# A change to a kernel

A Trainium2 kernel in raw Bass. Each change is traced through the code before it is run; then its result is given, and at the end why.

## The inputs

From the reference program:

~~~python
kernel_name = 'mk_decoder_preln_d1_seqx_r8_2789e7'
~~~

The reference program's inputs, by name, type and shape:

~~~text
x: float32 [32, 56, 128]
ctx_1024: float32 [32, 1500, 128]
L0_attn_Wq: float32 [128, 128]
L0_attn_Wk: float32 [128, 128]
L0_attn_Wv: float32 [128, 128]
L0_attn_Wo: float32 [128, 128]
L0_xattn_wq: float32 [128, 128]
L0_xattn_bq: float32 [128]
L0_xattn_wk: float32 [128, 128]
L0_xattn_bk: float32 [128]
L0_xattn_wv: float32 [128, 128]
L0_xattn_bv: float32 [128]
L0_xattn_wo: float32 [128, 128]
L0_xattn_bo: float32 [128]
L0_ffn_w_router: float32 [8, 128]
L0_ffn_w_gate: float32 [256, 128]
L0_ffn_w_down: float32 [8, 128, 256]
~~~

## The kernel

This version passes the check below. Parts that the changes do not touch are left out, as marked.

~~~python
from contextlib import ExitStack
import concourse.bass as bass
from concourse import mybir
F32 = mybir.dt.float32
F32R = mybir.dt.float32r
U32 = mybir.dt.uint32
ALU = mybir.AluOpType
ACT = mybir.ActivationFunctionType
AX = mybir.AxisListType
B, T, D, H, S = 32, 56, 128, 16, 1500
DH = D // H
NT = B // 2
HALF = 64
HT = H * T
KT, NK = 125, 12
NE, FH = 8, 256
CAPACITY = -(-B * T * 5 // (NE * 4))
KC, NKC = 500, 3
NG = HT // 128
HG = 4
VW = DH + 1
EPS = 1e-5
PACK = [("ident", 128), ("causal", T), ("mask_nat", H), ("mask_split", H), ("mask_stack", HG), ("mask_m", NG),
# ... lines 24 to 26 left out
PACK_AT = {}
PACK_N = 0
for _name, _width in PACK:
    PACK_AT[_name] = (PACK_N, PACK_N + _width)
    PACK_N += _width
def wait(eng, sem, value):
    if isinstance(value, int) and value <= 0:
        return
    eng.wait_ge(sem, value)
def mid(ap, n):
    return ap.unsqueeze(1).broadcast_to([ap.shape[0], n, ap.shape[1]])
def last(ap, n):
    return ap.unsqueeze(len(ap.shape)).broadcast_to([*ap.shape, n])
def layer_norm(nc, dve, x, work, stats, s, base):
    n = [base]
    def step(ins):
        n[0] += 1
        ins.then_inc(s["ln"], 1)
        dve.wait_ge(s["ln"], n[0])
# ... lines 46 to 49 left out
def build_self_attention(nc, x_dram, packed, ctxT, rot, pack, xres, oall, qh, cx, cosk, sink, kst, low, shared):
    with ExitStack() as ctx:
        sb = lambda name, shape, dt=F32: ctx.enter_context(nc.sbuf_tensor(name, shape, dt))
        sem = lambda name: ctx.enter_context(nc.semaphore("a_" + name))
        psum = lambda name, shape: ctx.enter_context(nc.psum_tensor("a_" + name, shape, F32))
        w = lambda name: pack[:, PACK_AT[name][0]:PACK_AT[name][1]]
        ident = w("ident")
        y_bank = psum("y_bank", [128, 512])
        prj_bank = psum("prj_bank", [128, 512])
        s_bank = psum("s_bank", [128, 2, 512])
        p_bank = psum("p_bank", [128, 2, 512])
        pv_bank = psum("pv_bank", [128, 512])
        out_bank = psum("out_bank", [128, 512])
        bn = sb("a_bn", [128, NT, 6])
        mv = sb("a_mv", [128, NT, 2])
        std = sb("a_std", [128, 3, NT])
# ... lines 66 to 75 left out
        oT = sb("a_oT", [128, 128])
        y2 = sb("a_y2", [128, NT, D])
        y2T = sb("a_y2T", [128, NT, 128])
        qa = sb("a_qa", [128, B, T])
        qb = sb("a_qb", [128, B, T])
        ql = low[:, :].rearrange("p (b t) -> p b t", t=T)
        names = ("pack_in v_zeroed pool_set zeroed x_in pads bn_done mv_done var_ready std_ready rstd_ready ytile_ready yT_mm yT_copied "
                 "prj_mm prj_copied v_mm v_copied kblk_ready s_mm masked max_ready shifted exp_done pT_mm pT_copied pv_mm "
                 "inv_ready on_ready oT_mm oT_copied out_mm x_added y2_ready y2T_mm y2T_copied q_mm q_biased q_cos "
                 "q_sin q_sum q_high q_low").split()
        s = {name: sem(name) for name in names}
        block = ctx.enter_context(nc.Block())
        def periods(eng, period):
            for p in range(-3, 2):
                period(p, p % 2)
            with eng.Fori(1, NT // 2 - 2) as it:
                for u in range(2):
                    period(2 * it + u, u)
            for p in range(NT - 4, NT + 1):
                period(p, p % 2)
        def has(p):
            return not isinstance(p, int) or 0 <= p < NT
        def tile(p):
            return bass.ds(p, 1) if not isinstance(p, int) else slice(p, p + 1)
        def high(act, c):
            rows = slice(8 * c, 8 * c + 8)
            act.wait_ge(s["q_sum"], c + 1)
            nc.scalar.activation(qh[:, rows, :].bitcast(F32R), qb[:, rows, :], ACT.Copy).then_inc(s["q_high"], 1)
        tail_banks = [s_bank[:, 0, :], s_bank[:, 1, :], p_bank[:, 0, :], p_bank[:, 1, :]]
        @block.sync
        def _(sp):
            sp.dma_start(pack[:, :], packed).then_inc(s["pack_in"], 16)
            xv = x_dram.rearrange("(i two) t d -> two t i d", two=2)
            sp.wait_ge(s["zeroed"], 2)
            sp.dma_start(xres[0:T, :, :], xv[0]).then_inc(s["x_in"], 16)
            sp.dma_start(xres[HALF:HALF + T, :, :], xv[1]).then_inc(s["x_in"], 16)
            sp.dma_start(cosk[:, :], rot[0]).then_inc(shared["rot_in"], 16)
            sp.dma_start(sink[:, :], rot[1]).then_inc(shared["rot_in"], 16)
            sp.dma_start(cx[:, 0, :], ctxT[0]).then_inc(shared["ctx_in0"], 16)
            sp.dma_start(cx[:, 1, :], ctxT[1]).then_inc(shared["ctx_in1"], 16)
        @block.gpsimd
        def _(pool):
            nc.gpsimd.memset(xres[:, NT // 2:NT, :], 0.0).then_inc(s["zeroed"], 1)
            nc.gpsimd.memset(att[:, :, :, :], 0.0).then_inc(s["pads"], 1)
            nc.gpsimd.memset(oall[:, :, :], 0.0).then_inc(s["pool_set"], 1)
            pool.wait_ge(s["pool_set"], 1)
            nc.gpsimd.memset(kst[96:128, :, :, :].bitcast(F32), 1.0).then_inc(s["pool_set"], 1)
            pool.wait_ge(s["pool_set"], 2)
            pool.wait_ge(s["pack_in"], 16)
            def period(p, u):
                q, b = p + 2, u % 2
                if has(q):
                    pool.wait_ge(s["prj_copied"], q + 1)
                    wait(pool, s["s_mm"], 2 * (q - 1))
                    for a in range(2):
                        kT = prj[:, b, 128 + HALF * a:128 + HALF * a + T]
                        nc.gpsimd.tensor_tensor(kblk[:, b, a, :, :], mid(kT, H), last(w("mask_nat"), T),
                                                ALU.mult).then_inc(s["kblk_ready"], 1)
            periods(pool, period)
            for c in range(4):
                rows = slice(8 * c, 8 * c + 8)
                pool.wait_ge(s["q_biased"], c + 1)
                nc.gpsimd.tensor_tensor(qb[:, rows, :], qa[:, rows, :], mid(w("cosq"), 8), ALU.mult)\
                    .then_inc(s["q_cos"], 1)
        @block.scalar
        def _(act):
            act.wait_ge(s["var_ready"], 1)
            nc.scalar.activation(std[:, 1, :], std[:, 0, :], ACT.Sqrt).then_inc(s["std_ready"], 1)
            def period(p, u):
                z, q, r, o = p + 3, p + 2, p + 1, p - 1
                b, other = u % 2, (u + 1) % 2
                if has(q):
                    act.wait_ge(s["prj_mm"], q + 1)
                    wait(act, s["s_mm"], 2 * (q - 1))
                    wait(act, s["kblk_ready"], 2 * (q - 1))
                    nc.scalar.activation(prj[:, b, :], prj_bank[:, 0:256], ACT.Copy).then_inc(s["prj_copied"], 1)
                if has(o):
                    act.wait_ge(s["oT_mm"], o + 1)
                    wait(act, s["out_mm"], o)
                    nc.scalar.activation(oT[:, :], out_bank[:, 0:128], ACT.Copy).then_inc(s["oT_copied"], 1)
                if has(z):
                    act.wait_ge(s["yT_mm"], z + 1)
                    wait(act, s["v_mm"], z - 1)
                    nc.scalar.activation(yT[:, other, :], y_bank[:, 0:128], ACT.Copy).then_inc(s["yT_copied"], 1)
                if has(p):
                    wait(act, s["pv_mm"], p)
                    for c in range(2):
                        act.wait_ge(s["pT_mm"], 2 * p + c + 1)
                        nc.scalar.activation(pT[:, 4 * c:4 * c + 4, :].rearrange("p h t -> p (h t)"),
                                             p_bank[:, c, :], ACT.Copy).then_inc(s["pT_copied"], 1)
                if has(r):
                    act.wait_ge(s["shifted"], r + 1)
                    a = att[:, other, :, 0:T]
                    nc.scalar.activation(a, a, ACT.Exp, scale=float(DH) ** -0.5).then_inc(s["exp_done"], 1)
                if has(q):
                    act.wait_ge(s["v_mm"], q + 1)
                    wait(act, s["pv_mm"], q - 1)
                    for a in range(2):
                        for odd in range(2):
                            ins = nc.scalar.activation(
                                vblk[HALF * odd:HALF * odd + T, b, a, :, odd, 0:DH],
                                y_bank[HALF * a:HALF * a + T, 128:256]
                                .rearrange("p (j two d) -> p j two d", two=2, d=DH)[:, :, odd, :], ACT.Copy)
                    ins.then_inc(s["v_copied"], 1)
            periods(act, period)
            act.wait_ge(s["var_ready"], 2)
            nc.scalar.activation(std[:, 1, :], std[:, 0, :], ACT.Sqrt).then_inc(s["std_ready"], 1)
            for c in range(4):
                act.wait_ge(s["y2T_mm"], c + 1)
                nc.scalar.activation(y2T[:, 4 * c:4 * c + 4, :].rearrange("p i t -> p (i t)"), tail_banks[c % 2],
                                     ACT.Copy).then_inc(s["y2T_copied"], 1)
                act.wait_ge(s["q_mm"], c + 1)
                nc.scalar.activation(qa[:, 8 * c:8 * c + 8, :],
                                     tail_banks[2 + c % 2].rearrange("p (b t) -> p b t", t=HALF)[:, :, 0:T],
                                     ACT.Identity, bias=w("bq")).then_inc(s["q_biased"], 1)
                if c > 0:
                    high(act, c - 1)
            high(act, 3)
        @block.tensor
        def _(pe):
            pe.wait_ge(s["pack_in"], 16)
            def period(p, u):
                z, q, r, o = p + 3, p + 2, p + 1, p - 1
                b, other = u % 2, (u + 1) % 2
                if has(q):
                    pe.wait_ge(s["yT_copied"], q + 1)
                    wait(pe, s["prj_copied"], q)
                    nc.tensor.matmul(prj_bank[:, 0:128], w("Wq"), yT[:, b, :], start=True, stop=True)
                    nc.tensor.matmul(prj_bank[:, 128:256], w("Wk"), yT[:, b, :], start=True, stop=True)\
                        .then_inc(s["prj_mm"], 1)
                if has(r):
                    if isinstance(r, int) and r == 0:
                        pe.wait_ge(s["pads"], 2)
                    wait(pe, s["masked"], r)
                    for hh in range(2):
                        for a in range(2):
                            if hh == 0:
                                pe.wait_ge(s["kblk_ready"], 2 * r + a + 1)
                            ins = nc.tensor.matmul(
                                s_bank[HALF * a:HALF * a + T, hh, 0:HT // 2],
                                prj[:, other, HALF * a:HALF * a + T],
                                kblk[:, other, a, 8 * hh:8 * hh + 8, :].rearrange("p h t -> p (h t)"),
                                start=True, stop=True)
                        ins.then_inc(s["s_mm"], 1)
                if has(q):
                    wait(pe, s["v_copied"], q)
                    nc.tensor.matmul(y_bank[:, 128:256], yT[:, b, :], w("Wv"), start=True, stop=True)\
                        .then_inc(s["v_mm"], 1)
                if has(o):
                    pe.wait_ge(s["on_ready"], o + 1)
                    wait(pe, s["x_added"], o)
                    nc.tensor.transpose(out_bank[:, 0:128], on[:, :], ident).then_inc(s["oT_mm"], 1)
                if has(z):
                    pe.wait_ge(s["ytile_ready"], z + 1)
                    wait(pe, s["yT_copied"], z)
                    nc.tensor.transpose(y_bank[:, 0:128], ytile[:, other, :], ident).then_inc(s["yT_mm"], 1)
                if has(p):
                    pe.wait_ge(s["exp_done"], p + 1)
                    wait(pe, s["pT_copied"], 2 * p)
                    for h in range(H // 2):
                        ins = nc.tensor.transpose(p_bank[:, h // 4, 128 * (h % 4):128 * (h % 4) + 128],
                                                  att[:, b, 2 * h:2 * h + 2, :].rearrange("p h t -> p (h t)"), ident)
                        if h % 4 == 3:
                            ins.then_inc(s["pT_mm"], 1)
                if has(o):
                    pe.wait_ge(s["oT_copied"], o + 1)
                    nc.tensor.matmul(out_bank[:, 128:256], oT[:, :], w("Wo"), start=True, stop=True)\
                        .then_inc(s["out_mm"], 1)
                if has(p):
                    pe.wait_ge(s["v_copied"], p + 1)
                    wait(pe, s["on_ready"], p)
                    for j in range(H // 2):
                        if j % 4 == 0:
                            pe.wait_ge(s["pT_copied"], 2 * p + j // 4 + 1)
                        for a in range(2):
                            ins = nc.tensor.matmul(pv_bank[HALF * a:HALF * a + T, 2 * VW * j:2 * VW * (j + 1)],
                                                   pT[:, j, HALF * a:HALF * a + T],
                                                   vblk[:, b, a, j, :, :].rearrange("p o d -> p (o d)"),
                                                   start=True, stop=True)
                    ins.then_inc(s["pv_mm"], 1)
            periods(pe, period)
            for c in range(4):
                pe.wait_ge(s["y2_ready"], c + 1)
                if c >= 2:
                    pe.wait_ge(s["y2T_copied"], c - 1)
                for j in range(4):
                    ins = nc.tensor.transpose(tail_banks[c % 2][:, 128 * j:128 * j + 128], y2[:, 4 * c + j, :], ident)
                ins.then_inc(s["y2T_mm"], 1)
                pe.wait_ge(s["y2T_copied"], c + 1)
                if c >= 2:
                    pe.wait_ge(s["q_biased"], c - 1)
                nc.tensor.matmul(tail_banks[2 + c % 2], w("xwq"),
                                 y2T[:, 4 * c:4 * c + 4, :].rearrange("p i t -> p (i t)"),
                                 start=True, stop=True).then_inc(s["q_mm"], 1)
        @block.vector
        def _(dve):
            nc.vector.memset(xres[:, 0:NT // 2, :], 0.0).then_inc(s["zeroed"], 1)
            nc.vector.memset(vblk[:, :, :, :, :, :], 0.0).then_inc(s["v_zeroed"], 1)
            dve.wait_ge(s["v_zeroed"], 1)
            for odd in range(2):
                nc.vector.memset(vblk[HALF * odd:HALF * odd + T, :, :, :, odd, DH:VW], 1.0)
            nc.vector.memset(s_bank[:, :, :], 0.0)
            pv = pv_bank[:, 0:H * VW].rearrange("p (j o d) -> p j o d", o=2, d=VW)
            nc.vector.memset(pv[:, :, :, 0:DH], 0.0)
            nc.vector.memset(pv[:, :, :, DH:VW], 1.0).then_inc(s["pads"], 1)
            def inverse_std(nth):
                dve.wait_ge(s["bn_done"], NT * nth)
                for i in range(NT):
                    ins = nc.vector.bn_aggr(mv[:, i, :], bn[:, i, :])
                ins.then_inc(s["mv_done"], 1)
                dve.wait_ge(s["mv_done"], nth)
                nc.vector.tensor_scalar(std[:, 0, :], mv[:, :, 1], EPS, None, ALU.add).then_inc(s["var_ready"], 1)
                dve.wait_ge(s["std_ready"], nth)
                nc.vector.reciprocal(std[:, 2, :], std[:, 1, :]).then_inc(s["rstd_ready"], 1)
                dve.wait_ge(s["rstd_ready"], nth)
            dve.wait_ge(s["x_in"], 32)
            for i in range(NT):
                nc.vector.bn_stats(bn[:, i, :], xres[:, i, :]).then_inc(s["bn_done"], 1)
            inverse_std(1)
            dve.wait_ge(s["pack_in"], 16)
            def normalise(out, i):
                flat = lambda ap: ap.rearrange("p i d -> p (i d)")
                return nc.vector.tensor_scalar(out, flat(xres[:, tile(i), :]), flat(mv[:, tile(i), 0:1]),
                                               std[:, 2, tile(i)], ALU.subtract, ALU.mult)
            def period(p, u):
                z, r, o = p + 3, p + 1, p - 1
                b, other = u % 2, (u + 1) % 2
                if has(o):
                    dve.wait_ge(s["pv_mm"], o + 1)
                    nc.vector.reciprocal(inv[:, :, :, :], pv[:, :, :, DH:VW]).then_inc(s["inv_ready"], 1)
                    dve.wait_ge(s["inv_ready"], o + 1)
                    wait(dve, s["oT_mm"], o)
                    nc.vector.tensor_tensor(on[:, :].rearrange("p (j o d) -> p j o d", o=2, d=DH),
                                            pv[:, :, :, 0:DH], inv[:, :, :, :].broadcast_to([128, H // 2, 2, DH]),
                                            ALU.mult).then_inc(s["on_ready"], 1)
                if has(z):
                    wait(dve, s["yT_mm"], z - 1)
                    normalise(ytile[:, other, :], z).then_inc(s["ytile_ready"], 1)
                if has(r):
                    wait(dve, s["pT_mm"], 2 * (r - 1))
                    a = att[:, other, :, 0:T]
                    if isinstance(r, int) and r == 0:
                        dve.wait_ge(s["pads"], 2)
                    for hh in range(2):
                        dve.wait_ge(s["s_mm"], 2 * r + hh + 1)
                        ins = nc.vector.tensor_tensor(
                            a[:, 8 * hh:8 * hh + 8, :], s_bank[:, hh, 0:HT // 2].rearrange("p (h t) -> p h t", t=T),
                            mid(w("causal"), 8), ALU.add)
                    ins.then_inc(s["masked"], 1)
                    dve.wait_ge(s["masked"], r + 1)
                    nc.vector.tensor_reduce(top[:, :], a, AX.X, ALU.max).then_inc(s["max_ready"], 1)
                    dve.wait_ge(s["max_ready"], r + 1)
                    nc.vector.tensor_tensor(a, a, last(top[:, :], T), ALU.subtract).then_inc(s["shifted"], 1)
                if has(o):
                    dve.wait_ge(s["out_mm"], o + 1)
                    x = xres[:, tile(o), :]
                    nc.vector.tensor_tensor(x, x, out_bank[:, 128:256].unsqueeze(1), ALU.add)\
                        .then_inc(s["x_added"], 1)
                    dve.wait_ge(s["x_added"], o + 1)
                    nc.vector.bn_stats(bn[:, tile(o), :].rearrange("p i n -> p (i n)"),
                                       x.rearrange("p i d -> p (i d)")).then_inc(s["bn_done"], 1)
            periods(dve, period)
            inverse_std(2)
            for i in range(NT):
                ins = normalise(y2[:, i, :], i)
                if i % 4 == 3:
                    ins.then_inc(s["y2_ready"], 1)
            sinq, lo, hi = w("sinq"), slice(0, 64), slice(64, 128)
            def low(c):
                rows = slice(8 * c, 8 * c + 8)
                dve.wait_ge(s["q_high"], c + 1)
                nc.vector.tensor_tensor(ql[:, rows, :], qb[:, rows, :], qh[:, rows, :], ALU.subtract)\
                    .then_inc(s["q_low"], 1)
            for c in range(4):
                rows = slice(8 * c, 8 * c + 8)
                dve.wait_ge(s["q_biased"], c + 1)
                nc.vector.tensor_tensor(ql[lo, rows, :], qa[hi, rows, :], mid(sinq[hi], 8), ALU.mult)
                nc.vector.tensor_tensor(ql[hi, rows, :], qa[lo, rows, :], mid(sinq[lo], 8), ALU.mult)\
                    .then_inc(s["q_sin"], 1)
                dve.wait_ge(s["q_sin"], c + 1)
                dve.wait_ge(s["q_cos"], c + 1)
                nc.vector.tensor_tensor(qb[:, rows, :], qb[:, rows, :], ql[:, rows, :], ALU.add)\
                    .then_inc(s["q_sum"], 1)
                if c > 0:
                    low(c - 1)
            low(3)
def build_cross_attention(nc, ctxT, pack, qh, q3, oall, cx, cosk, sink, kst, low, shared):
    with ExitStack() as ctx:
        sb = lambda name, shape, dt=F32: ctx.enter_context(nc.sbuf_tensor(name, shape, dt))
        sem = lambda name: ctx.enter_context(nc.semaphore("b_" + name))
        psum = lambda name, shape: ctx.enter_context(nc.psum_tensor("b_" + name, shape, F32))
        w = lambda name: pack[:, PACK_AT[name][0]:PACK_AT[name][1]]
# ... lines 368 to 393 left out
        KDMA = 16 * 24
        NS, NM = 2 * NK, NG * NKC
        block = ctx.enter_context(nc.Block())
        def periods(eng, period):
            for n in range(-2, 2):
                period(n, n % 2, n // 2)
            with eng.Fori(1, B // 2 - 1) as it:
                for u in range(2):
                    period(2 * it + u, u, it)
            for n in range(B - 2, B + 1):
                period(n, n % 2, n // 2)
        def has(n):
            return not isinstance(n, int) or 0 <= n < B
        def row(n):
            return bass.ds(n, 1) if not isinstance(n, int) else slice(n, n + 1)
        @block.sync
        def _(sp):
            for quad, src in enumerate((qh, qh, ql)):
                for half in range(2):
                    for g in range(4):
                        at = slice(64 * half + 16 * g, 64 * half + 16 * g + 16)
                        dst = slice(32 * quad + 16 * half, 32 * quad + 16 * half + 16)
                        sp.dma_start(q3[dst, g, :, :], src[at, :, :]).then_inc(s["q3_in"], 16)
            def period(n, u, it):
                m, o = n + 1, 1 - u
                if has(n + 3):
                    nxt = ctxT[n + 3] if isinstance(n, int) else \
                        ctxT[bass.ds(sp.snap(n + 3), 1)].rearrange("o p s -> (o p) s")
                made, used = 4 * m + 1, 3 * (m + 1)
                if not isinstance(n, int):
                    made, used = sp.snap(made), sp.snap(used)
                if has(m):
                    sp.wait_ge(s["qst_ready"], made)
                    for part_, dsts in (("h", (0, 64)), ("l", (32,))):
                        src = kh[:, o, :] if part_ == "h" else kl
                        for half in range(2):
                            for g in range(4):
                                at = slice(64 * half + 16 * g, 64 * half + 16 * g + 16)
                                for d in dsts:
                                    sp.dma_start(kst[d + 16 * half:d + 16 * half + 16, o, g, :].bitcast(F32),
                                                 src[at, :].bitcast(F32)).then_inc(kst_in[o], 16)
                if has(n + 3) and (not isinstance(n, int) or n >= -1):
                    sp.wait_ge(s["v_mm"], used)
                    sp.wait_ge(s["k_mm"], used)
                    sp.dma_start(cx[:, o, :], nxt).then_inc(ctx_in[o], 16)
            for n in range(-2, 2):
                period(n, n % 2, n // 2)
            with sp.Fori(1, B // 2 - 2) as it:
                for u in range(2):
                    period(2 * it + u, u, it)
            for n in range(B - 4, B):
                period(n, n % 2, n // 2)
        @block.gpsimd
        def _(pool):
            pool.wait_ge(s["rot_in"], 32)
            def block_queries(n, b):
                wait(pool, s["maxs_mm"], NM * (n - 1))
                nc.gpsimd.tensor_tensor(qblk[:, b, :].rearrange("p (h t) -> p h t", t=T),
                                        qh[:, row(n), :].broadcast_to([128, H, T]),
                                        last(w("mask_split"), T), ALU.mult).then_inc(s["qblk_ready"], 1)
            def period(n, u, it):
                m, k, o = n + 1, n + 2, 1 - u
                if has(m):
                    wait(pool, s["s_mm"], NS * (m - 1))
                    for g in range(4):
                        nc.gpsimd.tensor_tensor(
                            qst[0:96, o, HG * T * g:HG * T * (g + 1)].rearrange("p (h t) -> p h t", t=T),
                            q3[:, g, row(m), :].broadcast_to([96, HG, T]),
                            last(w("mask_stack")[0:96], T), ALU.mult).then_inc(s["qst_ready"], 1)
                if has(k):
                    wait(pool, s["kl_done"], k)
                    wait(pool, s["kh_done"], NKC * k)
                    for q in range(NKC):
                        at = slice(KC * q, KC * (q + 1))
                        pool.wait_ge(s["k_copied"], NKC * k + q + 1)
                        nc.gpsimd.tensor_tensor(kr[:, at], kb[:, at], cosk[:, at], ALU.mult)\
                            .then_inc(s["cos_done"], 1)
                        pool.wait_ge(s["cos_done"], NKC * k + q + 1)
                        pool.wait_ge(s["sin_done"], NKC * k + q + 1)
                        nc.gpsimd.tensor_tensor(kr[:, at], kr[:, at], ks[:, at], ALU.add).then_inc(s["k_sum"], 1)
                    block_queries(k, u)
                    pool.wait_ge(s["kh_done"], NKC * (k + 1))
                    wait(pool, kst_in[1 - u], KDMA * (it + u + 1))
                    if isinstance(k, int) and k == 0:
                        pool.wait_ge(s["q3_in"], 16 * 24)
                    nc.gpsimd.tensor_tensor(kl[:, :], kr[:, :], kh[:, u, :].bitcast(F32), ALU.subtract)\
                        .then_inc(s["kl_done"], 1)
            periods(pool, period)
        V_SLOT = {0: 0, 2: 1, 4: 2}
        K_SLOT = {1: 0, 3: 1, 5: 2}
        M_COUNT = [3, 3, 2, 3, 2, 3, 1, 2, 2]
        M_SLOT = [range(sum(M_COUNT[:i]), sum(M_COUNT[:i + 1])) for i in range(len(M_COUNT))]
        SIN_SLOT = {2: 0, 4: 1, 6: 2}
        HIGH_SLOT = {4: 0, 6: 1, 8: 2}
        ROW_SLOT = 9
        @block.scalar
        def _(act):
            def period(n, u, it):
                m, k, o = n + 1, n + 2, 1 - u
                for kt in range(NK):
                    if has(n):
                        wait(act, s["pv_mm"], NK * n + kt - 2)
                        for hh in range(2):
                            c = NS * n + 2 * kt + hh
                            act.wait_ge(s["s_mm"], c + 1)
                            nc.scalar.activation(prob[:, kt % 3, HT // 2 * hh:HT // 2 * (hh + 1)],
                                                 exp_bank[0:KT, (2 * kt + hh) % 3, 0:HT // 2],
                                                 ACT.Exp).then_inc(s["exp_done"], 1)
                    if kt == 0 and has(n - 1):
                        act.wait_ge(s["pv_mm"], NK * n)
                        wait(act, s["oT_mm"], n - 1)
                        nc.scalar.activation(osb[:, :, :, 0:T].rearrange("p j a t -> p (j a) t"),
                                             o_bank[:, :, :].rearrange("p j (a t) -> p (j a) t", t=T), ACT.Copy).then_inc(s["o_copied"], 1)
                    if kt in V_SLOT and has(m):
                        q = V_SLOT[kt]
                        act.wait_ge(s["v_mm"], 3 * m + q + 1)
                        wait(act, s["pv_mm"], NK * n)
                        if q == 0 and isinstance(n, int) and n <= 0:
                            act.wait_ge(s["ones_ready"], 1)
                        nc.scalar.activation(
                            v[:, o, 4 * q:4 * q + 4, :, 0:DH].rearrange("p k h d -> p (k h) d"),
                            v_bank[0:KT, :].rearrange("p (kh d) -> p kh d", d=DH), ACT.Copy).then_inc(s["v_copied"], 1)
                    if kt in K_SLOT and has(k):
                        q = K_SLOT[kt]
                        act.wait_ge(s["k_mm"], 3 * k + q + 1)
                        wait(act, s["cos_done"], NKC * (k - 1) + q + 1)
                        wait(act, s["sin_done"], NKC * (k - 1) + q + 1)
                        nc.scalar.activation(kb[:, KC * q:KC * (q + 1)], k_bank[:, 0:KC], ACT.Identity,
                                             bias=w("bk")).then_inc(s["k_copied"], 1)
                    if kt in HIGH_SLOT and has(k):
                        q = HIGH_SLOT[kt]
                        act.wait_ge(s["k_sum"], NKC * k + q + 1)
                        wait(act, s["maxs_mm"], NM * (k - 1))
                        wait(act, kst_in[u], KDMA * (it + 1))
                        nc.scalar.activation(kh[:, u, KC * q:KC * (q + 1)], kr[:, KC * q:KC * (q + 1)],
                                             ACT.Copy).then_inc(s["kh_done"], 1)
            periods(act, period)
        @block.tensor
        def _(pe):
            def products(n, u, kt):
                pe.wait_ge(s["exp_done"], NS * n + 2 * kt + 2)
                if kt == 0:
                    if isinstance(n, int) and n == 0:
                        pe.wait_ge(s["ones_ready"], 1)
                    pe.wait_ge(s["v_copied"], 3 * (n + 1))
                    wait(pe, s["o_copied"], n)
                for j in range(H // 2):
# ... lines 541 to 611 left out
            def min_rows(n):
                return min(3 * (n + 3), 3 * B) if isinstance(n, int) else 3 * (n + 3)
            periods(pe, period)
        @block.vector
        def _(dve):
            nc.vector.memset(v[:, :, :, :, DH:VW], 1.0)
            nc.vector.memset(qst[96:128, :, :].bitcast(F32), 0.0)
            nc.vector.memset(osb[:, :, :, :], 0.0)
            nc.vector.memset(o_bank[:, :, :], 0.0).then_inc(s["ones_ready"], 1)
            dve.wait_ge(s["rot_in"], 32)
            lo, hi = slice(0, 64), slice(64, 128)
            def period(n, u, it):
                m, k, o = n + 1, n + 2, 1 - u
                for kt in range(NK):
                    if kt < len(M_SLOT) and has(m):
                        if kt == 0:
                            wait(dve, s["max_ready"], m)
                        for c in M_SLOT[kt]:
                            dve.wait_ge(s["maxs_mm"], NM * m + c + 1)
                            nc.vector.tensor_reduce(part[:, c % NG, c // NG:c // NG + 1],
                                                    max_bank[:, (o + c) % 2, 0:KC], AX.X, ALU.max)\
                                .then_inc(s["chunk_max"], 1)
                    if kt in SIN_SLOT and has(k):
                        q = SIN_SLOT[kt]
                        at = slice(KC * q, KC * (q + 1))
                        dve.wait_ge(s["k_copied"], NKC * k + q + 1)
                        wait(dve, s["k_sum"], NKC * (k - 1) + q + 1)
                        nc.vector.tensor_tensor(ks[lo, at], kb[hi, at], sink[hi, at], ALU.mult)
                        nc.vector.tensor_tensor(ks[hi, at], kb[lo, at], sink[lo, at], ALU.mult)\
                            .then_inc(s["sin_done"], 1)
                    if kt == ROW_SLOT and has(m):
                        dve.wait_ge(s["chunk_max"], NM * (m + 1))
                        wait(dve, s["mT_mm"], m)
                        nc.vector.tensor_reduce(mx[:, :], part[:, :, :], AX.X, ALU.max, negate=True)\
                            .then_inc(s["max_ready"], 1)
                    if kt == ROW_SLOT and has(n - 1):
                        dve.wait_ge(s["oT_mm"], n)
                        for a in range(2):
                            ov = k_bank[HALF * a:HALF * a + T, 0:256].rearrange("p (j q r) -> p j q r", j=2, r=32)
                            nc.vector.reciprocal(inv[HALF * a:HALF * a + T, :, :, :],
                                                 ov[:, :, :, VW * a + DH:VW * a + VW]).then_inc(s["inv_ready"], 1)
                        dve.wait_ge(s["inv_ready"], 2 * n)
                        dst = oall[HALF * o:HALF * o + T, row_tile(n - 1, it, u), :]\
                            .rearrange("p i (j q a d) -> p (i j) q a d", j=2, a=2, d=DH)
                        for a in range(2):
                            ov = k_bank[HALF * a:HALF * a + T, 0:256].rearrange("p (j q r) -> p j q r", j=2, r=32)
                            ins = nc.vector.tensor_tensor(dst[:, :, :, a, :], ov[:, :, :, VW * a:VW * a + DH],
                                                          inv[HALF * a:HALF * a + T, :, :, :]
                                                          .broadcast_to([T, 2, 4, DH]), ALU.mult)
                        ins.then_inc(s["o_ready"], 1)
                    if kt == ROW_SLOT and has(m):
                        dve.wait_ge(s["mT_mm"], m + 1)
                        wait(dve, s["s_mm"], NS * (m - 1))
                        nc.vector.tensor_tensor(qst[96:96 + NG, o, :].rearrange("p (g r) -> p g r", r=128),
                                                mid(v_bank[0:NG, 0:128], NG), last(w("mask_m")[0:NG], 128),
                                                ALU.mult).then_inc(s["row_ready"], 1)
            def row_tile(n, it, u):
                t = it if u == 1 else it - 1
                return bass.ds(t, 1) if not isinstance(t, int) else slice(t, t + 1)
            periods(dve, period)
def build_experts(nc, pack, wd_dram, xres, oall, out_dram):
    with ExitStack() as ctx:
        sb = lambda name, shape, dt=F32: ctx.enter_context(nc.sbuf_tensor(name, shape, dt))
        sem = lambda name: ctx.enter_context(nc.semaphore("c_" + name))
        bank = [ctx.enter_context(nc.psum_tensor(f"c_bank{i}", [128, 512], F32)) for i in range(8)]
        w = lambda name: pack[:, PACK_AT[name][0]:PACK_AT[name][1]]
        ident = w("ident")
        NC, CT = 4, NT // 4
        O_BANK = [bank[4 + c % 3] for c in range(NC)]
        H_BANK = [bank[2 + k % 4] for k in range(2 * NC)]
        E_BANK = [[bank[6], bank[7]], [bank[2], bank[3]]]
        oT = sb("c_oT", [128, NT, 128])
        bias = sb("c_bias", [128, D])
        bn = sb("c_bn", [128, NT, 6])
        mv = sb("c_mv", [128, NT, 2])
        std = sb("c_std", [128, 3, NT])
# ... lines 688 to 718 left out
        def chunk(ap, c):
            return ap[:, CT * c:CT * (c + 1), :].rearrange("p i t -> p (i t)")
        def tile(i):
            return bass.ds(i, 1) if not isinstance(i, int) else slice(i, i + 1)
        @block.sync
        def _(sp):
            sp.dma_start(wd[:, :, :], wd_dram).then_inc(s["wd_in"], 16)
            ov = out_dram.rearrange("(i two) t d -> two t i d", two=2)
            for c in range(NC):
                sp.wait_ge(s["sum_done"], CT * (c + 1))
                at = slice(CT * c, CT * (c + 1))
                sp.dma_start(ov[0][:, at, :], acc[0:T, at, :]).then_inc(s["out_in"], 16)
                sp.dma_start(ov[1][:, at, :], acc[HALF:HALF + T, at, :]).then_inc(s["out_in"], 16)
            sp.wait_ge(s["out_in"], 16 * 2 * NC)
        @block.gpsimd
        def _(pool):
            for c in range(NC):
                pool.wait_ge(s["bias_copied"], 1)
                at = slice(CT * c, CT * (c + 1))
                nc.gpsimd.tensor_tensor(xres[:, at, :], xres[:, at, :], mid(bias[:, :], CT), ALU.add)\
                    .then_inc(s["bias_added"], 1)
            for f in range(2):
                pool.wait_ge(s["wdh_ready"], f + 1)
                nc.gpsimd.tensor_tensor(wdl[:, f, :], wd[:, f, :], wdh[:, f, :].bitcast(F32), ALU.subtract)\
                    .then_inc(s["wdl_ready"], 1)
            def low(i, u):
                pool.wait_ge(s["hidh_ready"], i + 1)
                wait(pool, s["e_mm"], 2 * (i - 1))
                nc.gpsimd.tensor_tensor(hidl[:, u, :, :], hid[:, :, tile(i), :].rearrange("p f i t -> p (f i) t"),
                                        hidh[:, u, :, :].bitcast(F32), ALU.subtract).then_inc(s["hidl_ready"], 1)
            def output(i, u):
                pool.wait_ge(s["acc_step"], NE * (i + 1))
                a = acc[:, tile(i), :].rearrange("p i d -> p (i d)")
                nc.gpsimd.tensor_tensor(a, a, odd_acc[:, u, :], ALU.add).then_inc(s["sum_done"], 1)
            for i in range(2):
                low(i, i)
            with pool.Fori(0, NT // 2 - 1) as it:
                for u in range(2):
                    low(2 * it + u + 2, u)
                    output(2 * it + u, u)
            for i in range(NT - 2, NT):
                output(i, i % 2)
        @block.scalar
        def _(act):
            for c in range(NC):
                act.wait_ge(s["oT_mm"], c + 1)
                nc.scalar.activation(chunk(oT, c), bank[c][:, :], ACT.Copy).then_inc(s["oT_copied"], 1)
                if c == 1:
                    act.wait_ge(s["bias_mm"], 1)
                    nc.scalar.activation(bias[:, :], bank[7][:, 128:256], ACT.Copy).then_inc(s["bias_copied"], 1)
            act.wait_ge(s["wd_in"], 16)
            for f in range(2):
                nc.scalar.activation(wdh[:, f, :], wd[:, f, :], ACT.Copy).then_inc(s["wdh_ready"], 1)
            act.wait_ge(s["var_ready"], 1)
            nc.scalar.activation(std[:, 1, :], std[:, 0, :], ACT.Sqrt).then_inc(s["std_ready"], 1)
            for c in range(NC):
                act.wait_ge(s["yT_mm"], c + 1)
                nc.scalar.activation(chunk(yT, c), bank[c][:, :], ACT.Copy).then_inc(s["yT_copied"], 1)
            act.wait_ge(s["gap_ready"], 1)
            nc.scalar.activation(ex[:, :, :], ex[:, :, :], ACT.Exp)
            nc.scalar.activation(gate[:, 1, :], gate[:, 0, :], ACT.Exp).then_inc(s["ex_ready"], 1)
            for k in range(2 * NC):
                c, f = k // 2, k % 2
                act.wait_ge(s["h_mm"], k + 1)
                nc.scalar.activation(chunk(hid[:, f, :, :], c), H_BANK[k][:, :], ACT.Silu).then_inc(s["h_done"], 1)
            def high(i, u):
                wait(act, s["e_mm"], 2 * (i - 1))
                nc.scalar.activation(hidh[:, u, :, :], hid[:, :, tile(i), :].rearrange("p f i t -> p (f i) t"),
                                     ACT.Copy).then_inc(s["hidh_ready"], 1)
            act.wait_ge(s["h_done"], 2 * NC)
            for i in range(2):
                high(i, i)
            with act.Fori(1, NT // 2) as it:
                for u in range(2):
                    high(2 * it + u, u)
# ... lines 794 to 813 left out
            def logits(c):
                pe.wait_ge(s["yT_copied"], c + 1)
                if c >= 2:
                    pe.wait_ge(s["logit_ready"], c - 1)
                for i in range(CT):
                    ins = nc.tensor.matmul(bank[6 + c % 2][:, NE * i:NE * i + NE], yT[:, CT * c + i, :], w("wr"),
                                           start=True, stop=True)
                ins.then_inc(s["lg_mm"], 1)
# ... lines 822 to 829 left out
            def hidden(k):
                c, f = k // 2, k % 2
                wait(pe, s["h_done"], k - 3)
                nc.tensor.matmul(H_BANK[k][:, :], w("wg")[:, 128 * f:128 * f + 128], chunk(yT, c),
                                 start=True, stop=True).then_inc(s["h_mm"], 1)
# ... lines 835 to 878 left out
            nc.vector.tensor_scalar(std[:, 0, :], mv[:, :, 1], EPS, None, ALU.add).then_inc(s["var_ready"], 1)
# ... lines 880 to 888 left out
            def step(ins):
                n[0] += 1
                ins.then_inc(s["step"], 1)
                dve.wait_ge(s["step"], n[0])
# ... lines 893 to 964 left out
def build(nc, x, ctxT, rot, packed, wd, out):
    with ExitStack() as ctx:
        sb = lambda name, shape, dt=F32: ctx.enter_context(nc.sbuf_tensor(name, shape, dt))
        xres = sb("xres", [128, NT, D])
        oall = sb("oall", [128, NT, D])
        pack = sb("pack", [128, PACK_N])
        with ExitStack() as attention:
            sb = lambda name, shape, dt=F32: attention.enter_context(nc.sbuf_tensor(name, shape, dt))
# ... lines 973 to 978 left out
            low = sb("low", [128, B * T])
            shared = {name: attention.enter_context(nc.semaphore(name)) for name in ("rot_in", "ctx_in0", "ctx_in1")}
# ... lines 981 to 983 left out
def kernel(x, ctx_1024, L0_attn_Wq, L0_attn_Wk, L0_attn_Wv, L0_attn_Wo, L0_xattn_wq, L0_xattn_bq, L0_xattn_wk,
# ... lines 985 to 990 left out
    def tables(length, inverse, factor):
        f32 = np.float32
        base = (np.arange(0, DH, 2, dtype=f32) + f32(0.4 * DH)) / f32(1.4 * DH)
        low = -length // 2
# ... lines 995 to 1002 left out
        return np.tile(cos, (2 * H, 1)), np.concatenate([np.tile(sin, (H, 1)), -np.tile(sin, (H, 1))])
# ... lines 1004 to 1030 left out
    packed = np.ascontiguousarray(np.concatenate([c[name] for name, _ in PACK], axis=1))
# ... lines 1032 to 1039 left out
    args = [nc.dram_tensor(k, v.shape, mybir.dt.from_np(v.dtype), kind="ExternalInput").ap()
            for k, v in arrays.items()]
    out = nc.dram_tensor("out", (B, T, D), F32, kind="ExternalOutput").ap()
# ... lines 1043 to 1046 left out
~~~

## The check

Each version is built for the chip and then run in the instruction-level simulator with its race detector on. The run must end, and the outputs must be finite and agree with the reference within bounds. A version can fail by a data race, a semaphore race, a deadlock, NaN or inf, wrong values, a read of memory that it has not written, or a refusal by the build. The simulator fills memory that was never written with NaN and refuses most reads of bytes that still belong to an earlier tile.

## Change 1, to the kernel above

~~~diff
--- before.py
+++ after.py
@@ -79,20 +79,24 @@
         qa = sb("a_qa", [128, B, T])
         qb = sb("a_qb", [128, B, T])
         ql = low[:, :].rearrange("p (b t) -> p b t", t=T)
-        names = ("pack_in v_zeroed pool_set zeroed x_in pads bn_done mv_done var_ready std_ready rstd_ready ytile_ready yT_mm yT_copied "
+        names = ("pack_in v_zeroed pool_set zeroed first_in x_in pads bn_done mv_done var_ready std_ready rstd_ready ytile_ready yT_mm yT_copied "
                  "prj_mm prj_copied v_mm v_copied kblk_ready s_mm masked max_ready shifted exp_done pT_mm pT_copied pv_mm "
                  "inv_ready on_ready oT_mm oT_copied out_mm x_added y2_ready y2T_mm y2T_copied q_mm q_biased q_cos "
                  "q_sin q_sum q_high q_low").split()
         s = {name: sem(name) for name in names}
         block = ctx.enter_context(nc.Block())
-        def periods(eng, period):
+        def periods(eng, period, early=lambda: None, late=lambda: None):
             for p in range(-3, 2):
                 period(p, p % 2)
             with eng.Fori(1, NT // 2 - 2) as it:
                 for u in range(2):
                     period(2 * it + u, u)
-            for p in range(NT - 4, NT + 1):
+            for p in range(NT - 4, NT - 1):
                 period(p, p % 2)
+            period(NT - 1, (NT - 1) % 2)
+            early()
+            period(NT, NT % 2)
+            late()
         def has(p):
             return not isinstance(p, int) or 0 <= p < NT
         def tile(p):
@@ -101,14 +105,18 @@
             rows = slice(8 * c, 8 * c + 8)
             act.wait_ge(s["q_sum"], c + 1)
             nc.scalar.activation(qh[:, rows, :].bitcast(F32R), qb[:, rows, :], ACT.Copy).then_inc(s["q_high"], 1)
-        tail_banks = [s_bank[:, 0, :], s_bank[:, 1, :], p_bank[:, 0, :], p_bank[:, 1, :]]
+        tail_banks = [s_bank[:, 0, :], s_bank[:, 1, :], prj_bank[:, :], y_bank[:, :]]
+        EARLY = 12
+        FIRST = 4
         @block.sync
         def _(sp):
-            sp.dma_start(pack[:, :], packed).then_inc(s["pack_in"], 16)
             xv = x_dram.rearrange("(i two) t d -> two t i d", two=2)
             sp.wait_ge(s["zeroed"], 2)
-            sp.dma_start(xres[0:T, :, :], xv[0]).then_inc(s["x_in"], 16)
-            sp.dma_start(xres[HALF:HALF + T, :, :], xv[1]).then_inc(s["x_in"], 16)
+            for at, loaded in ((slice(0, FIRST), "first_in"), (slice(FIRST, NT), "x_in")):
+                if loaded == "x_in":
+                    sp.dma_start(pack[:, :], packed).then_inc(s["pack_in"], 16)
+                sp.dma_start(xres[0:T, at, :], xv[0][:, at, :]).then_inc(s[loaded], 16)
+                sp.dma_start(xres[HALF:HALF + T, at, :], xv[1][:, at, :]).then_inc(s[loaded], 16)
             sp.dma_start(cosk[:, :], rot[0]).then_inc(shared["rot_in"], 16)
             sp.dma_start(sink[:, :], rot[1]).then_inc(shared["rot_in"], 16)
             sp.dma_start(cx[:, 0, :], ctxT[0]).then_inc(shared["ctx_in0"], 16)
@@ -131,16 +139,20 @@
                         kT = prj[:, b, 128 + HALF * a:128 + HALF * a + T]
                         nc.gpsimd.tensor_tensor(kblk[:, b, a, :, :], mid(kT, H), last(w("mask_nat"), T),
                                                 ALU.mult).then_inc(s["kblk_ready"], 1)
-            periods(pool, period)
-            for c in range(4):
+            def cosines(c):
                 rows = slice(8 * c, 8 * c + 8)
                 pool.wait_ge(s["q_biased"], c + 1)
                 nc.gpsimd.tensor_tensor(qb[:, rows, :], qa[:, rows, :], mid(w("cosq"), 8), ALU.mult)\
                     .then_inc(s["q_cos"], 1)
+            periods(pool, period)
+            for c in range(4):
+                cosines(c)
         @block.scalar
         def _(act):
-            act.wait_ge(s["var_ready"], 1)
-            nc.scalar.activation(std[:, 1, :], std[:, 0, :], ACT.Sqrt).then_inc(s["std_ready"], 1)
+            def root(nth, at):
+                act.wait_ge(s["var_ready"], nth)
+                nc.scalar.activation(std[:, 1, at], std[:, 0, at], ACT.Sqrt).then_inc(s["std_ready"], 1)
+            root(1, slice(0, FIRST))
             def period(p, u):
                 z, q, r, o = p + 3, p + 2, p + 1, p - 1
                 b, other = u % 2, (u + 1) % 2
@@ -157,6 +169,8 @@
                     act.wait_ge(s["yT_mm"], z + 1)
                     wait(act, s["v_mm"], z - 1)
                     nc.scalar.activation(yT[:, other, :], y_bank[:, 0:128], ACT.Copy).then_inc(s["yT_copied"], 1)
+                    if isinstance(z, int) and z == 0:
+                        root(2, slice(FIRST, NT))
                 if has(p):
                     wait(act, s["pv_mm"], p)
                     for c in range(2):
@@ -177,10 +191,7 @@
                                 y_bank[HALF * a:HALF * a + T, 128:256]
                                 .rearrange("p (j two d) -> p j two d", two=2, d=DH)[:, :, odd, :], ACT.Copy)
                     ins.then_inc(s["v_copied"], 1)
-            periods(act, period)
-            act.wait_ge(s["var_ready"], 2)
-            nc.scalar.activation(std[:, 1, :], std[:, 0, :], ACT.Sqrt).then_inc(s["std_ready"], 1)
-            for c in range(4):
+            def queries(c):
                 act.wait_ge(s["y2T_mm"], c + 1)
                 nc.scalar.activation(y2T[:, 4 * c:4 * c + 4, :].rearrange("p i t -> p (i t)"), tail_banks[c % 2],
                                      ACT.Copy).then_inc(s["y2T_copied"], 1)
@@ -188,9 +199,18 @@
                 nc.scalar.activation(qa[:, 8 * c:8 * c + 8, :],
                                      tail_banks[2 + c % 2].rearrange("p (b t) -> p b t", t=HALF)[:, :, 0:T],
                                      ACT.Identity, bias=w("bq")).then_inc(s["q_biased"], 1)
-                if c > 0:
-                    high(act, c - 1)
-            high(act, 3)
+            def early():
+                root(3, slice(0, EARLY))
+                for c in range(3):
+                    queries(c)
+            def late():
+                high(act, 0)
+                root(4, slice(EARLY, NT))
+                high(act, 1)
+                queries(3)
+                high(act, 2)
+                high(act, 3)
+            periods(act, period, early, late)
         @block.tensor
         def _(pe):
             pe.wait_ge(s["pack_in"], 16)
@@ -253,20 +273,33 @@
                                                    vblk[:, b, a, j, :, :].rearrange("p o d -> p (o d)"),
                                                    start=True, stop=True)
                     ins.then_inc(s["pv_mm"], 1)
-            periods(pe, period)
-            for c in range(4):
+            def transposes(c):
                 pe.wait_ge(s["y2_ready"], c + 1)
                 if c >= 2:
                     pe.wait_ge(s["y2T_copied"], c - 1)
                 for j in range(4):
                     ins = nc.tensor.transpose(tail_banks[c % 2][:, 128 * j:128 * j + 128], y2[:, 4 * c + j, :], ident)
                 ins.then_inc(s["y2T_mm"], 1)
+            def queries(c):
                 pe.wait_ge(s["y2T_copied"], c + 1)
                 if c >= 2:
                     pe.wait_ge(s["q_biased"], c - 1)
+                else:
+                    pe.wait_ge(s["v_copied"], NT)
                 nc.tensor.matmul(tail_banks[2 + c % 2], w("xwq"),
                                  y2T[:, 4 * c:4 * c + 4, :].rearrange("p i t -> p (i t)"),
                                  start=True, stop=True).then_inc(s["q_mm"], 1)
+            def early():
+                transposes(0)
+                transposes(1)
+                queries(0)
+                transposes(2)
+                queries(1)
+                queries(2)
+            def late():
+                transposes(3)
+                queries(3)
+            periods(pe, period, early, late)
         @block.vector
         def _(dve):
             nc.vector.memset(xres[:, 0:NT // 2, :], 0.0).then_inc(s["zeroed"], 1)
@@ -278,21 +311,23 @@
             pv = pv_bank[:, 0:H * VW].rearrange("p (j o d) -> p j o d", o=2, d=VW)
             nc.vector.memset(pv[:, :, :, 0:DH], 0.0)
             nc.vector.memset(pv[:, :, :, DH:VW], 1.0).then_inc(s["pads"], 1)
-            def inverse_std(nth):
-                dve.wait_ge(s["bn_done"], NT * nth)
-                for i in range(NT):
+            def inverse_std(nth, added, tiles):
+                dve.wait_ge(s["bn_done"], added)
+                at = slice(tiles[0], tiles[-1] + 1)
+                for i in tiles:
                     ins = nc.vector.bn_aggr(mv[:, i, :], bn[:, i, :])
                 ins.then_inc(s["mv_done"], 1)
                 dve.wait_ge(s["mv_done"], nth)
-                nc.vector.tensor_scalar(std[:, 0, :], mv[:, :, 1], EPS, None, ALU.add).then_inc(s["var_ready"], 1)
+                nc.vector.tensor_scalar(std[:, 0, at], mv[:, at, 1], EPS, None, ALU.add).then_inc(s["var_ready"], 1)
                 dve.wait_ge(s["std_ready"], nth)
-                nc.vector.reciprocal(std[:, 2, :], std[:, 1, :]).then_inc(s["rstd_ready"], 1)
+                nc.vector.reciprocal(std[:, 2, at], std[:, 1, at]).then_inc(s["rstd_ready"], 1)
                 dve.wait_ge(s["rstd_ready"], nth)
-            dve.wait_ge(s["x_in"], 32)
-            for i in range(NT):
-                nc.vector.bn_stats(bn[:, i, :], xres[:, i, :]).then_inc(s["bn_done"], 1)
-            inverse_std(1)
-            dve.wait_ge(s["pack_in"], 16)
+            def first_stats(nth, tiles):
+                for i in tiles:
+                    nc.vector.bn_stats(bn[:, i, :], xres[:, i, :]).then_inc(s["bn_done"], 1)
+                inverse_std(nth, tiles[-1] + 1, tiles)
+            dve.wait_ge(s["first_in"], 32)
+            first_stats(1, range(FIRST))
             def normalise(out, i):
                 flat = lambda ap: ap.rearrange("p i d -> p (i d)")
                 return nc.vector.tensor_scalar(out, flat(xres[:, tile(i), :]), flat(mv[:, tile(i), 0:1]),
@@ -311,6 +346,9 @@
                 if has(z):
                     wait(dve, s["yT_mm"], z - 1)
                     normalise(ytile[:, other, :], z).then_inc(s["ytile_ready"], 1)
+                    if isinstance(z, int) and z == 0:
+                        dve.wait_ge(s["x_in"], 32)
+                        first_stats(2, range(FIRST, NT))
                 if has(r):
                     wait(dve, s["pT_mm"], 2 * (r - 1))
                     a = att[:, other, :, 0:T]
@@ -334,19 +372,13 @@
                     dve.wait_ge(s["x_added"], o + 1)
                     nc.vector.bn_stats(bn[:, tile(o), :].rearrange("p i n -> p (i n)"),
                                        x.rearrange("p i d -> p (i d)")).then_inc(s["bn_done"], 1)
-            periods(dve, period)
-            inverse_std(2)
-            for i in range(NT):
-                ins = normalise(y2[:, i, :], i)
-                if i % 4 == 3:
-                    ins.then_inc(s["y2_ready"], 1)
             sinq, lo, hi = w("sinq"), slice(0, 64), slice(64, 128)
-            def low(c):
+            def low_part(c):
                 rows = slice(8 * c, 8 * c + 8)
                 dve.wait_ge(s["q_high"], c + 1)
                 nc.vector.tensor_tensor(ql[:, rows, :], qb[:, rows, :], qh[:, rows, :], ALU.subtract)\
                     .then_inc(s["q_low"], 1)
-            for c in range(4):
+            def rotate(c):
                 rows = slice(8 * c, 8 * c + 8)
                 dve.wait_ge(s["q_biased"], c + 1)
                 nc.vector.tensor_tensor(ql[lo, rows, :], qa[hi, rows, :], mid(sinq[hi], 8), ALU.mult)
@@ -356,9 +388,23 @@
                 dve.wait_ge(s["q_cos"], c + 1)
                 nc.vector.tensor_tensor(qb[:, rows, :], qb[:, rows, :], ql[:, rows, :], ALU.add)\
                     .then_inc(s["q_sum"], 1)
-                if c > 0:
-                    low(c - 1)
-            low(3)
+            def early():
+                inverse_std(3, NT + NT - 1, range(EARLY))
+                second_norm(range(EARLY))
+            def late():
+                inverse_std(4, NT + NT, range(EARLY, NT))
+                second_norm(range(EARLY, NT))
+                for c in range(4):
+                    rotate(c)
+                    if c > 0:
+                        low_part(c - 1)
+                low_part(3)
+            def second_norm(tiles):
+                for i in tiles:
+                    ins = normalise(y2[:, i, :], i)
+                    if i % 4 == 3:
+                        ins.then_inc(s["y2_ready"], 1)
+            periods(dve, period, early, late)
 def build_cross_attention(nc, ctxT, pack, qh, q3, oall, cx, cosk, sink, kst, low, shared):
     with ExitStack() as ctx:
         sb = lambda name, shape, dt=F32: ctx.enter_context(nc.sbuf_tensor(name, shape, dt))
~~~

### Trace

**Step 1. The diff, hunk by hunk.**
- Names: adds semaphore `first_in`.
- `periods`: adds callbacks. `early()` runs between `period(15)` and `period(16)`, and `late()` after `period(16)`.
- `tail_banks`: entries 2 and 3 become `prj_bank` and `y_bank`. Adds `EARLY = 12`, `FIRST = 4`.
- sync: x loads split into tiles 0..3 (`first_in`) and 4..15 (`x_in`), with `pack` loaded between them.
- gpsimd: the cosine loop becomes `cosines(c)`, run after the periods as before.
- scalar: `root(nth, at)` on `std`, and a call `root(2, ...)` inside the period at z == 0. `early` holds root(3) and queries 0..2. `late` holds high(0), root(4), high(1), queries(3), high(2), high(3).
- tensor: `transposes` and `queries` are split over early and late, with a new wait on `v_copied` NT.
- vector: partial `inverse_std`, `first_stats`, `second_norm`, `rotate`, `low_part`. The DVE wait on `pack_in` is removed.

**Step 2. Loads.** The first pair adds 16 + 16 to `first_in`, and the vector engine waits for 32. The second pair does the same for `x_in`. Each threshold is the full sum of its pair, so both DMAs have landed. The Trainium skill's DMA page says only the full increment means all data landed. `sp.wait_ge(s["zeroed"], 2)` still precedes all four, so the memsets cannot overwrite x.

**Step 3. Does the removed `pack_in` wait on the vector engine expose a read of `pack`?** The first such read is `mid(w("causal"), 8)` at r = 0, after `dve.wait_ge(s["s_mm"], 1)`. The tensor engine raises `s_mm` only after its own `pe.wait_ge(s["pack_in"], 16)`. The chain orders the load before the read. `sinq` is read later still.

**Step 4. Split first statistics.** `first_stats(1, range(4))` raises `bn_done` to 4 and waits for 4. Scalar `root(1)` waits for `var_ready` 1 and raises `std_ready` to 1. At p = -3, z = 0, the vector engine normalises tile 0 and raises `ytile_ready`. It then waits for `x_in` and runs `first_stats(2, range(4, 16))`, with `bn_done` 16 and `var_ready` 2.

Could `root(2)` be stuck behind `yT_mm` 1? The tensor engine's transpose of tile 0 needs only `ytile_ready` 1, which was raised before the second statistics. Scalar copies it and reaches root(2). No cycle exists here. Tile 4 is normalised at p = 1, after all of this.

**Step 5. Counts at `early`.** At `period(15)`, o = 14, so the vector engine has added tiles 0..14. `bn_done` is 16 + 15 = 31, and `inverse_std(3, NT + NT - 1, range(EARLY))` waits for 31. That is met. `var_ready` becomes 3, scalar `root(3)` follows its own `period(15)`, and `std_ready` becomes 3. `second_norm(range(12))` raises `y2_ready` to 3.

**Step 6. Handshake in `early`.** The tensor engine does transposes 0 and 1, then queries(0) on `y2T_copied` 1. Scalar copies chunk 0, then waits for `q_mm` 1, which queries(0) gives. transposes(2) needs `y2T_copied` 1. queries(1) needs 2, which scalar reaches after `q_biased` 1. queries(2) needs `y2T_copied` 3 and `q_biased` 1. All three chunks finish, with `q_biased` at 3.

**Step 7. Are the new banks free?** queries(0) writes `prj_bank`, whose last reader is the scalar copy for q = 15 at p = 13. queries(1) writes `y_bank`, whose last reader is the `vblk` copy for q = 15, also at p = 13. Scalar's `v_copied` 16 is attached to the last of four copies, and the skill's PSUM page says ScalarE queues are strict FIFO. The added `pe.wait_ge(s["v_copied"], NT)` covers both. queries(2) returns to `prj_bank` behind `q_biased` 1. `s_bank` was last read by the mask adds for r = 15 at p = 14. `masked` 16 was awaited on the vector engine before `y2_ready`, so transposes(0) and (1) are ordered after them.

**Step 8. `period(16)`.** o = 15. The vector engine raises `on_ready` 16, the tensor engine transposes and raises `oT_mm` 16, and scalar copies. The tensor engine then raises `out_mm` 16. The vector engine adds and raises `bn_done` to 32. None of these waits depends on a late action, so every engine reaches `late()`.

**Step 9. `late` on scalar against `late` on vector.** The scalar order begins:
- `high(act, 0)`, which contains `act.wait_ge(s["q_sum"], c + 1)`, so `q_sum` >= 1;
- then `root(4, slice(EARLY, NT))`, which raises `std_ready` to 4.

The vector order begins:
- `inverse_std(4, NT + NT, range(EARLY, NT))`, which contains `dve.wait_ge(s["std_ready"], nth)`, so `std_ready` >= 4;
- then `second_norm`, and only after that `rotate(0)`, which has the first `.then_inc(s["q_sum"], 1)`.

Is `q_sum` raised anywhere earlier? The vector `early` has only `inverse_std(3)` and `second_norm`. The gpsimd part raises `q_cos`, not `q_sum`. `rotate` is the sole incrementer and is called only in `late`. `q_sum` is therefore 0 when scalar waits for 1.

Is `std_ready` 4 available otherwise? Only `root` raises it, once per call. Three calls precede, so it is 3. Each engine runs its stream in order, so scalar cannot pass its wait to reach root(4), nor can vector pass its own to reach rotate(0). The cycle is closed.

**Step 10. Remaining places.** The tensor engine's transposes(3) waits for `y2_ready` 4, which also never arrives. gpsimd finishes cosines 0..2 and stops at `q_biased` 4. The writes to `qb` by gpsimd go to a region that nothing else touches meanwhile, so the stall is not preceded by a race there. No operand form is new for its engine: the slices of `std` and `mv` are ordinary fp32 ranges, and each transpose and matmul still writes within one bank.

**Step 11. Weighing.** The startup split, the bank reuse and the early stage hold by the lines quoted. The late stage has a circular wait independent of timing: scalar needs `q_sum` 1 before giving `std_ready` 4, and vector needs `std_ready` 4 before giving `q_sum` 1. No earlier certain fault was found. The forecast is a deadlock at the end of self-attention.

Verdict before the run: it deadlocks (chance of passing: 2 in 100).

### Result

The version deadlocked.

~~~text
DeadlockException: Deadlock detected!
simulate(): machine quiescent with 20 timeline(s) still parked — deadlock:
  core 0 I-1194: parked on SemWait { wait: SyncWait { sync_type: semaphore, id: 113, ant_name: Some("a_std_ready"), wait_mode: sem_ge_imm, wait_value: Some(4), wait_reg: None }, receive_overhead_ns: 7 }
  core 0 I-1244: parked on SemWait { wait: SyncWait { sync_type: semaphore, id: 97, ant_name: Some("barrier_Pool_Activation_PE_DVE_SP_release"), wait_mode: sem_ge_imm, wait_value: Some(1), wait_reg: None }, receive_overhead_ns: 0 }
  core 0 I-129: parked on SemWait { wait: SyncWait { sync_type: semaphore, id: 141, ant_name: Some("a_q_biased"), wait_mode: sem_ge_imm, wait_value: Some(4), wait_reg: None }, receive_overhead_ns: 35 }
[cut]
~~~

## Trying a fix

Step 9 found it: the parked wait for `a_std_ready` 4 is the vector engine's in `inverse_std(4, ...)`, and `a_q_biased` 4 is gpsimd's stop in step 10. Scalar's `q_sum` line is cut. A repair must issue `root(4, ...)` before `high(act, 0)`.

~~~diff
--- before.py
+++ after.py
@@ -205,6 +205,6 @@
                     queries(c)
             def late():
+                root(4, slice(EARLY, NT))
                 high(act, 0)
-                root(4, slice(EARLY, NT))
                 high(act, 1)
                 queries(3)
~~~

root(4) now needs only `var_ready` 4, which the vector engine raises before waiting. rotate(0) and rotate(1) give `q_sum` 2 without chunk 3, so high(0), high(1) and then queries(3) run; rotate(3) finds `q_biased` 4. low_part(0) and low_part(1) find `q_high` 1 and 2 already due. No count changes. The remaining risk is a race in the moved banks or split loads that the stall hid; the quoted waits cover those. Chance of passing: 92 in 100.

The patched version passed the check.

The run confirms that `root(4, ...)` ahead of `high(act, 0)` cures the deadlock; the patched version was not run on a chip. The try's "A repair must issue" is too strong: `rotate(0)` ahead of `inverse_std(4, ...)` on the vector engine would also open the cycle. Given up is the intended rounding of chunk 0 ahead of the last root. The startup split and the bank reuse passed along with it, but no run tested either alone.

## Why change 1 failed

The deciding rule comes from the code: a wait cannot be met by an increment queued behind another wait that depends on it. Before the change, scalar took its second root and vector its second `inverse_std` ahead of their chunk loops, so no `q_sum` wait stood before that root. A chip would hang too (not run), since the Trainium skill's page on debugging hangs lists unsatisfiable semaphore waits as a cause of hangs.

The trace in hindsight. The forecast of a deadlock was right. Step 9 decided it, by setting the first wait of scalar's `late` against the first waits of vector's and finding `rotate` the sole source of `q_sum`. Its count of three `root` calls before the fourth agrees with the reported wait, and so does step 10's stop of gpsimd.

The other counts hold when redone: `bn_done` 31 before `inverse_std(3, ...)` and 32 after `period(16)`, `y2_ready` 3 after `second_norm(range(12))`. Step 4's "needs only `ytile_ready` 1" leaves out the tensor engine's opening `pe.wait_ge(s["pack_in"], 16)`; the sync engine's load meets that wait without `root(2, ...)` or the second statistics, so the step's conclusion stands. The bank reuse of step 7 and the startup split of steps 2 to 4 are unchanged in the patched version, whose pass supports them in the simulator.

To carry over. When a loop over chunks is split into stages on several in-order engines, write the waits and increments of each new stage side by side and check that every wait has its increment ahead of any wait that depends on it. Here scalar ran `high(act, 0)` before `root(4, ...)`, while vector ran `inverse_std(4, ...)` before `rotate(0)`.
